# A change to a kernel

A Trainium2 kernel in raw Bass. Each change is traced through the code before it is run; then its result is given, and at the end why.

## The inputs

The reference program's inputs, by name, type and shape:

~~~text
x: float32 [32, 128, 128]
ctx_2048: float32 [32, 128, 256]
L0_attn_attn_mask: int32 [2, 256]
L0_attn_W_q: float32 [16, 128, 64]
L0_attn_W_k: float32 [16, 128, 64]
L0_attn_W_v: float32 [16, 128, 64]
L0_attn_W_o: float32 [16, 64, 128]
L0_attn_b_q: float32 [16, 64]
L0_attn_b_k: float32 [16, 64]
L0_attn_b_v: float32 [16, 64]
L0_attn_b_o: float32 [128]
L0_attn_ln_w: float32 [128]
L0_attn_ln_b: float32 [128]
L0_xattn_w_qkv: float32 [384, 128]
L0_xattn_w_proj: float32 [128, 128]
L0_xattn_b_proj: float32 [128]
L0_ffn_gate_w: float32 [8, 128]
L0_ffn_gate_proj_w: float32 [8, 256, 128]
L0_ffn_up_proj_w: float32 [8, 256, 128]
L0_ffn_down_proj_w: float32 [8, 128, 256]
~~~

## The kernel

This version passes the check below. Parts that the changes do not touch are left out, as marked.

~~~python
from contextlib import ExitStack
import concourse.bass as bass
from concourse import mybir
F32 = mybir.dt.float32
BF16 = mybir.dt.bfloat16
F16 = mybir.dt.float16
I32 = mybir.dt.int32
ALU = mybir.AluOpType
ACT = mybir.ActivationFunctionType
AX_X = mybir.AxisListType.X
P = 128
NB = 32
# ... lines 13 to 20 left out
UNITS = 4
ROWS = 32
SHIFT = 16.0
X2_SCALE = 16.0
W2_SCALE = 16.0
QKV_SCALE = X2_SCALE * W2_SCALE
KEYS2 = 2 * P
NE = 8
# ... lines 29 to 47 left out
NORM_SCALE = 256.0
W_SCALE = 256.0
H_SCALE = 16.0
Z_SCALE = 4.0
# ... lines 52 to 67 left out
def run_batches(eng, first, last, body, steps, after={}):
# ... lines 69 to 85 left out
def build(nc, x, ctx, W_q, W_k, W_v, W_o, b_q, b_k, b_v, b_o, ln_w, ln_b, w_qkv, w_proj, b_proj,
          gate_w, gate_proj_w, up_proj_w, down_proj_w, out):
    es = ExitStack()
    with es:
        def sb(name, shape, dt=F32):
            return es.enter_context(nc.sbuf_tensor(name, shape, dt))
# ... lines 92 to 100 left out
        ident = sb("ident", [P, P])
# ... lines 102 to 157 left out
        xT_hi = sb("xT_hi", [P, P], F16)
        xT_lo = sb("xT_lo", [P, P], F16)
        wqR_hi = sb("wqR_hi", [P, 4, 4, 4, E2], F16)
        wqR_lo = sb("wqR_lo", [P, 4, 4, 4, E2], F16)
        wkR_hi = sb("wkR_hi", [P, 4, 4, 4, E2], F16)
        wkR_lo = sb("wkR_lo", [P, 4, 4, 4, E2], F16)
        w2_hi = sb("w2_hi", [P, 3, P], F16)
        w2_lo = sb("w2_lo", [P, 3, P], F16)
        k_bias = sb("k_bias", [P, 1])
        keys4 = sb("keys4", [P, H, 4, E2], F16)
        q_sub = sb("q_sub", [P, 4, P], F16)
        k_sub = sb("k_sub", [P, 4, P], F16)
        q_part = sb("q_part", [P, 2, 4, P], F16)
        q_shifted = sb("q_shifted", [P, 2, 4, P], F16)
        kT2 = sb("kT2", [P, 3, 4, KEYS2], F16)
        va = sb("va", [P, 3, 2, H, ROWS])
        nmax2 = sb("nmax2", [P, 2, 4, 4])
        padded = sb("padded", [P, 4, 4, ROWS], F16)
        zn = sb("zn", [P, H, E2])
# ... lines 177 to 184 stand in the diff
        gates = sb("gates", [P, 6, NE])
        rt_e = sb("rt_e", [P, 6, NE])
        rt_a = sb("rt_a", [P, 6])
        rt_b = sb("rt_b", [P, 6])
        pair_sum = sb("pair_sum", [P, 6])
        pair_inv = sb("pair_inv", [P, 6])
        total = sb("total", [P, NB])
        topw = sb("topw", [P, NB, TOPK])
        chosen_b = sb("chosen_b", [P, NB, TOPK, NE], BF16)
# ... lines 194 to 196 left out
        slot = sb("slot", [P, NB, TOPK], I32)
        xg = sb("xg", [P, 2, 2, CAPACITY], F16)
# ... lines 199 to 202 left out
        hidden = va[:, :, :, :, :].rearrange("p a k h r -> p (a k h r)").bitcast(F16).rearrange(
# ... lines 204 to 211 left out
        ps = [es.enter_context(nc.psum_tensor(f"ps{i}", [P, 512], F32)) for i in range(8)]
# ... lines 213 to 241 left out
        sa_residual = sem("sa_residual")
        ca_stats = sem("ca_stats"); ca_mean_var = sem("ca_mean_var"); ca_var_eps = sem("ca_var_eps")
        ca_rstd = sem("ca_rstd")
        ca_bias_added = sem("ca_bias_added"); ca_norm = sem("ca_norm")
        ca_context_values = sem("ca_context_values")
        ca_xT_in_bank = sem("ca_xT_in_bank"); ca_xT_high = sem("ca_xT_high"); ca_xT_taken = sem("ca_xT_taken"); high_weights_ready = sem("high_weights_ready")
        ca_context_keys = sem("ca_context_keys"); ca_context_high = sem("ca_context_high")
        ca_keys_in_bank = sem("ca_keys_in_bank"); ca_keys_taken = sem("ca_keys_taken")
        ca_q_in_bank = sem("ca_q_in_bank"); ca_q_subgh = sem("ca_q_subgh"); ca_q_packed = sem("ca_q_packed")
        ca_k_in_bank = sem("ca_k_in_bank"); ca_k_subgh = sem("ca_k_subgh"); ca_k_packed = sem("ca_k_packed")
        ca_v_in_bank = sem("ca_v_in_bank"); ca_v_taken = sem("ca_v_taken")
# ... lines 253 to 257 left out
        ca_inverse_sums = sem("ca_inverse_sums"); ca_normalised = sem("ca_normalised")
        ca_zT_in_bank = sem("ca_zT_in_bank"); ca_zT_taken = sem("ca_zT_taken")
        ca_output = sem("ca_output"); ca_residual = sem("ca_residual")
        ff_stats = sem("ff_stats"); ff_mean_var = sem("ff_mean_var"); ff_var_eps = sem("ff_var_eps")
        ff_rstd = sem("ff_rstd")
        ff_norm = sem("ff_norm"); ff_xT_in_bank = sem("ff_xT_in_bank"); ff_xT_taken = sem("ff_xT_taken")
        ff_x_high = sem("ff_x_high"); ff_x_split = sem("ff_x_split")
        logits_in_bank = sem("logits_in_bank"); logits_taken = sem("logits_taken")
        logits_shifted = sem("logits_shifted"); gates_exp = sem("gates_exp"); routing_step = sem("routing_step")
        chosen_ready = sem("chosen_ready"); ranks_in_bank = sem("ranks_in_bank"); ranks_taken = sem("ranks_taken")
# ... lines 268 to 281 left out
        def _(sp):
# ... lines 283 to 291 left out
            sp.dma_start(raw_s[0:NE, 4, :], gate_w).then_inc(raw_s_loaded, 16)
            sp.dma_start(x_all[:, 4:NB, :], xr[:, 4:NB, :]).then_inc(x_rest_loaded, 16)
# ... lines 294 to 296 left out
            for k in range(TOPK):
                sp.dma_start(y_part[k].rearrange("(p j) d -> p j d", p=P),
                             blank[:, 0:D].bitcast(F32).unsqueeze(1).to_broadcast([P, NB, D])).then_inc(y_zeroed, 16)
# ... lines 300 to 309 left out
            sp.wait_ge(sa_z_in_bank, HALVES * NB)
# ... lines 311 to 326 left out
            sp.wait_ge(rows_scattered, 16 * NB * TOPK)
# ... lines 328 to 341 left out
        def _(pool):
            nc.gpsimd.memset(ident[:, :], 0.0).then_inc(const_filled, 1)
# ... lines 344 to 356 left out
            nc.gpsimd.iota(rev_i[:, :], pattern=[[-1, NE]], base=NE, channel_multiplier=0).then_inc(const_ready, 1)
# ... lines 358 to 363 left out
            nc.gpsimd.tensor_copy(ident_b[:, :], ident[:, :]).then_inc(const_ready, 1)
            nc.gpsimd.tensor_copy(ident_h[:, :], ident[:, :]).then_inc(const_ready, 1)
            def self_attention(b, parity, valid, steps):
                for g in steps:
                    if g == 3 and valid(2):
# ... lines 369 to 375 left out
                        nc.gpsimd.tensor_tensor(xT_lo[:, :], xT[:, :], xT_hi[:, :], ALU.subtract).then_inc(sa_x_low, 1)
                    off, u, _ = back(b, parity, g, 1, G1)
                    if valid(off):
# ... lines 379 to 381 left out
                        nc.gpsimd.tensor_tensor(pr, pr, bcast(rinv[:, u, :], P), ALU.mult).then_inc(sa_probs, 1)
                    if valid(2):
                        n = b + 2
                        if g == 0:
                            pool.wait_ge(sa_mean_var, n + 1)
                            pool.sem_inc(alone)
                            nc.gpsimd.tensor_scalar(ve[:, 0:1], mv[:, 0, 1:2], 1.0 + EPS, EPS ** 2,
                                                    ALU.mult, ALU.add).then_inc(sa_var_eps, 1)
# ... lines 390 to 397 left out
            def cross_attention(b, parity, valid, steps):
                for g in steps:
                    if g == 0 and valid(1):
                        n = b + 1
                        pool.wait_ge(context_loaded, 16 * n + 16)
                        if valid(-2):
                            pool.wait_ge(ca_values_applied, UNITS * (b - 2) + UNITS)
# ... lines 405 to 408 left out
                    if g == 1 and valid(-3):
# ... lines 410 to 412 left out
                        nc.gpsimd.tensor_scalar(ve[:, 3:4], mv[:, 3, 1:2], EPS, NORM_SCALE ** -2,
                                                ALU.add, ALU.mult).then_inc(ff_var_eps, 1)
                        pool.wait_ge(ff_var_eps, n + 1)
                        nc.gpsimd.tensor_tensor(rstd[:, 3:4], ve[:, 3:4], neg_half[:, :], ALU.pow).then_inc(ff_rstd, 1)
                        pool.wait_ge(ff_rstd, n + 1)
                        if n > 0:
                            pool.wait_ge(ff_xT_in_bank, n)
# ... lines 420 to 426 stand in the diff
                        nc.gpsimd.tensor_scalar(ve[:, 2:3], mv[:, 2, 1:2], EPS, None, ALU.add).then_inc(ca_var_eps, 1)
                        pool.wait_ge(ca_var_eps, n + 1)
                        nc.gpsimd.tensor_tensor(rstd[:, 2:3], ve[:, 2:3], neg_half[:, :], ALU.pow).then_inc(ca_rstd, 1)
                        pool.wait_ge(ca_rstd, n + 1)
                        if valid(1):
                            pool.wait_ge(ca_xT_in_bank, n)
                        nc.gpsimd.tensor_scalar(xn2[:, :], x_all[:, n, :], mv[:, 2, 0:1], rstd[:, 2:3],
                                                ALU.subtract, ALU.mult).then_inc(ca_norm, 1)
                    if g == 3 and valid(-3):
                        m = b - 3
                        pool.wait_ge(ff_norm, m + 1)
                        pool.sem_inc(alone)
                        nc.gpsimd.tensor_copy(rows_hi[:, m, :], xn3[:, :]).then_inc(ff_x_high, 1)
                        pool.wait_ge(ff_x_high, m + 1)
                        nc.gpsimd.tensor_tensor(rows_lo[:, m, :], xn3[:, :], rows_hi[:, m, :],
                                                ALU.subtract).then_inc(ff_x_split, 1)
                    if g == 3 and valid(2):
                        n = b + 2
                        pool.wait_ge(context_loaded, 16 * n + 16)
                        if valid(1):
                            pool.wait_ge(ca_keys_in_bank, n)
# ... lines 448 to 452 left out
                        nc.gpsimd.tensor_tensor(keys4[:, :, 1, :], keys, keys4[:, :, 0, :],
                                                ALU.subtract).then_inc(ca_context_keys, 1)
                    if g == 3 and valid(2):
                        n = b + 2
                        pool.wait_ge(ca_norm, n + 1)
# ... lines 458 to 466 left out
            def prepare():
# ... lines 468 to 472 left out
                nc.gpsimd.iota(row_ids, pattern=[[P, NB]], base=0, channel_multiplier=1).then_inc(blank_ready, 1)
# ... lines 474 to 495 left out
        def _(act):
# ... lines 497 to 502 left out
            for i, w in enumerate((wq, wk, wv)):
                act.wait_ge(qkv_loaded[i], 16)
                nc.scalar.activation(w1_hi[:, i, :, :], w[:, :, :], ACT.Copy, scale=W_SCALE).then_inc(w1_high_ready, 1)
            act.wait_ge(wo_loaded, 32)
            nc.scalar.activation(wo_hi[:, :, :], wo[:, :, :], ACT.Copy, scale=W_SCALE).then_inc(wo_high_ready, 1)
            def self_attention(b, parity, valid, steps):
                def copy_transposed(g):
                    off, u, _ = back(b, parity, g, 2, G1)
                    if valid(off):
                        act.wait_ge(sa_pT_in_bank, G1 * (b + off) + u + 1)
                        nc.scalar.copy(probsT[:, u, :], ps[6][:, :]).then_inc(sa_pT_taken, 1)
# ... lines 514 to 521 left out
                for g in steps:
# ... lines 523 to 529 left out
                    if g == 2 and valid(-1):
# ... lines 531 to 533 left out
                        for half in range(HALVES):
                            act.wait_ge(sa_z_in_bank, HALVES * n + half + 1)
                            nc.scalar.activation(zT_hi[:, 4 * half:4 * half + 4, :], ps[half][:, :], ACT.Copy,
                                                 scale=Z_SCALE).then_inc(sa_z_high, 1)
# ... lines 538 to 542 left out
                    if g == 3 and valid(1):
                        n, np_ = b + 1, (parity + 1) % 2
                        for half in range(2):
                            act.wait_ge(sa_projected, 6 * n + 5 + half)
                            nc.scalar.activation(v1[:, np_, 512 * half:512 * half + 512], ps[4 + half][:, :], ACT.Copy,
                                                 scale=1.0 / (X1_SCALE * W_SCALE)).then_inc(sa_v_taken, 1)
            def cross_attention(b, parity, valid, steps):
                near = 6 if valid(0) else 4
                for g in steps:
                    if g == 0 and valid(1):
                        n = b + 1
                        act.wait_ge(ca_q_in_bank, n + 1)
                        nc.scalar.activation(q_sub[:, :, :], ps[near][:, :], ACT.Identity,
                                             scale=low_q[:, 0:1]).then_inc(ca_q_subgh, 1)
                    if g == 0 and valid(-1):
                        n = b - 1
                        act.wait_ge(ca_shift_in_bank, n + 1)
                        nc.scalar.copy(q_shifted[:, n % 2, :, :], ps[5][:, :]).then_inc(ca_shifted, 1)
                    if g == 1 and valid(1):
                        n = b + 1
# ... lines 563 to 585 stand in the diff
                        if t >= 2:
                            act.wait_ge(ca_values_applied, t - 1)
# ... lines 588 to 593 stand in the diff
                        nc.scalar.copy(z_aug, ps[4][:, :]).then_inc(ca_z_taken, 1)
                    if g == 1:
                        for t, b0, n in routed(b, 1):
                            act.wait_ge(logits_shifted, t + 1)
                            nc.scalar.activation(gates[:, 0:n, :], gates[:, 0:n, :], ACT.Exp).then_inc(gates_exp, 1)
            def take_weights(e, part):
# ... lines 600 to 602 left out
                nc.scalar.activation(w_hi[:, e, tiles, :], bank[:, 0:(tiles.stop - tiles.start) * P], ACT.Copy,
                                     scale=W_SCALE).then_inc(weights_high, 1)
            run_batches(act, -1, NB - 2, self_attention, range(G1))
            run_joined(self_attention, cross_attention)
            run_batches(act, 0, NB + 2, cross_attention, range(UNITS))
            for e in range(3):
                peel(cross_attention, NB + 2 + e, range(UNITS))
# ... lines 610 to 619 left out
            for n in range(UNITS_OF_ROWS):
                l, c, e, k, first, tiles = unit_of(n)
                width = tiles * P
                for i in range(HT):
# ... lines 624 to 626 left out
                    nc.scalar.activation(silu[:, n % 2, i, 0:width], ps[i][:, 0:width], ACT.Silu,
                                         scale=1.0 / (NORM_SCALE * W_SCALE)).then_inc(silu_ready, 1)
# ... lines 629 to 635 left out
                nc.scalar.copy(h_hi[:, n % 4, :, 0:width], hT[:, n % 2, :, 0:width]).then_inc(hidden_high, 1)
        @block.vector
        def _(dve):
            dve.wait_ge(ln_transposed, 1)
            nc.vector.tensor_scalar(lnwb[:, :], ps[1][:, 0:2], X1_SCALE, None, ALU.mult).then_inc(ln_ready, 1)
            dve.wait_ge(ln_ready, 1)
            def self_attention(b, parity, valid, steps):
# ... lines 643 to 655 left out
                for g in steps:
                    if g == 3 and valid(2):
# ... lines 658 to 660 left out
                        nc.vector.tensor_scalar(xT[:, :], ps[7][:, 0:P], lnwb[:, 0:1], lnwb[:, 1:2],
                                                ALU.mult, ALU.add).then_inc(sa_xT_taken, 1)
# ... lines 663 to 672 left out
                    if g == 2 and valid(-1):
                        for half in range(HALVES):
                            dve.wait_ge(sa_z_high, HALVES * (b - 1) + half + 1)
                            nc.vector.scalar_tensor_tensor(
                                out=zT_lo[:, 4 * half:4 * half + 4, :], in0=ps[half][:, :].rearrange("p (t q) -> p t q", t=4),
                                scalar=Z_SCALE, in1=zT_hi[:, 4 * half:4 * half + 4, :], op0=ALU.mult,
                                op1=ALU.subtract).then_inc(sa_z_taken, 1)
# ... lines 680 to 695 left out
                    if valid(2):
# ... lines 697 to 705 left out
                        if g == 1:
                            dve.wait_ge(sa_rstd, n + 1)
                            nc.vector.tensor_scalar(xn[:, :], x_all[:, n, :], mv[:, 0, 0:1], rstd[:, 0:1],
                                                    ALU.subtract, ALU.mult).then_inc(sa_norm, 1)
                    if g == 3 and valid(-1):
# ... lines 711 to 713 left out
                        nc.vector.scalar_tensor_tensor(out=x_all[:, n, :], in0=ps[7][:, P:2 * P],
                                                       scalar=1.0 / (Z_SCALE * W_SCALE), in1=x_all[:, n, :],
                                                       op0=ALU.mult, op1=ALU.add).then_inc(sa_residual, 1)
            def prepare():
# ... lines 718 to 722 left out
                for i, w in enumerate((wq, wk, wv)):
                    dve.wait_ge(w1_high_ready, i + 1)
                    nc.vector.scalar_tensor_tensor(out=w1_lo[:, i, :, :], in0=w[:, :, :], scalar=W_SCALE,
                                                   in1=w1_hi[:, i, :, :], op0=ALU.mult,
                                                   op1=ALU.subtract).then_inc(w1_low_ready, 1)
            def prepare_cross():
# ... lines 729 to 734 left out
                for i, f in enumerate((E2 ** -0.5, 1.0, 1.0)):
                    nc.vector.tensor_scalar(w2_hi[:, i, :], wqkvT[:, i, :], f * W2_SCALE, None,
                                            ALU.mult).then_inc(high_weights_ready, 1)
                dve.wait_ge(high_weights_ready, 3)
                for i, f in enumerate((E2 ** -0.5, 1.0, 1.0)):
                    nc.vector.scalar_tensor_tensor(out=w2_lo[:, i, :], in0=wqkvT[:, i, :], scalar=f * W2_SCALE,
                                                   in1=w2_hi[:, i, :], op0=ALU.mult,
                                                   op1=ALU.subtract).then_inc(high_weights_ready, 1)
# ... lines 743 to 750 left out
                nc.vector.scalar_tensor_tensor(out=wo_lo[:, :, :], in0=wo[:, :, :], scalar=W_SCALE, in1=wo_hi[:, :, :],
                                               op0=ALU.mult, op1=ALU.subtract).then_inc(wo_low_ready, 1)
                dve.wait_ge(bv_wo_summed, 1)
                dve.wait_ge(row_biases_loaded, 32)
                nc.vector.tensor_scalar(gateT[:, :], ps[6][:, P:P + NE], 1.0 / NORM_SCALE, None,
                                        ALU.mult).then_inc(raw_s_taken, 1)
# ... lines 757 to 762 left out
                nc.vector.tensor_scalar(k_bias[:, :], jmask[:, 3:4], SHIFT, None, ALU.mult).then_inc(masks_ready, 1)
                dve.wait_ge(masks_ready, 2)
                dve.wait_ge(values_zeroed, 2)
            def pack(dst, part, bank):
                return nc.vector.scalar_tensor_tensor(out=dst, in0=bank, scalar=1.0 / QKV_SCALE, in1=part,
                                                      op0=ALU.mult, op1=ALU.add)
# ... lines 769 to 773 left out
            def shift(t, b0, n):
                own = slice(b0, b0 + n)
                then(nc.vector.reduce_max(rt_a[:, 0:n], logits[:, own, :], AX_X))
                nc.vector.tensor_tensor(gates[:, 0:n, :], logits[:, own, :], bcast(rt_a[:, 0:n], NE),
                                        ALU.subtract).then_inc(logits_shifted, 1)
# ... lines 779 to 806 left out
            def place(t, b0, n):
# ... lines 808 to 818 left out
                then(nc.vector.scalar_tensor_tensor(out=ov, in0=ov, scalar=float(NOWHERE), in1=rk, op0=ALU.mult, op1=ALU.add))
                then(nc.vector.tensor_tensor(ov, ov, chosen_b[:, own, :, :].rearrange("p b k e -> p b (k e)"), ALU.mult))
                then(nc.vector.reduce_sum(slot_f[:, 0:n, :], ov.rearrange("p b (k e) -> p b k e", k=TOPK), AX_X))
                nc.vector.tensor_copy(slot[:, own, :], slot_f[:, 0:n, :]).then_inc(slots_ready, 1)
            def cross_attention(b, parity, valid, steps):
                near = 6 if valid(0) else 4
                for g in steps:
                    if g == 2 and valid(-2):
# ... lines 827 to 829 left out
                        nc.vector.reciprocal(rinv2[:, :], zq[:, :, E2]).then_inc(ca_inverse_sums, 1)
                        dve.wait_ge(ca_inverse_sums, n + 1)
                        nc.vector.tensor_tensor(zn[:, :, :], zq[:, :, 0:E2], bcast(rinv2[:, :], E2),
                                                ALU.mult).then_inc(ca_normalised, 1)
# ... lines 834 to 855 stand in the diff
                        for a in range(2):
                            last = nc.vector.reduce_max(nmax2[:, b % 2, t:t + 2, l + a],
                                                        ps[a][:, :].rearrange("p (t k) -> p t k", t=2), AX_X, negate=True)
                        last.then_inc(ca_max, 1)
                    if g == 0 and valid(1):
# ... lines 861 to 864 left out
                        pack(q_part[:, n % 2, :, :], q_sub[:, :, :],
                             ps[near][:, :].rearrange("p (t q) -> p t q", t=4)).then_inc(ca_q_packed, 1)
                    if g == 0 and valid(-3):
# ... lines 868 to 870 left out
                        nc.vector.tensor_tensor(x_all[:, n, :], ps[7][:, P:2 * P], x_all[:, n, :],
                                                ALU.add).then_inc(ca_residual, 1)
                        dve.wait_ge(ca_residual, n + 1)
# ... lines 874 to 878 left out
                    if g == 0 and valid(2):
                        n = b + 2
                        dve.sem_inc(alone)
                        nc.vector.bn_stats(bst[:, 2, :], x_all[:, n, :]).then_inc(ca_stats, 1)
# ... lines 883 to 893 stand in the diff
                            dve.wait_ge(ca_shift_in_bank, b)
                        nc.vector.tensor_scalar(padded[:, :, :, 24], nmax2[:, b % 2, :, :], 1.0 / SHIFT, None,
                                                ALU.mult).then_inc(ca_max_high, 1)
                        dve.wait_ge(ca_max_high, b + 1)
# ... lines 898 to 903 stand in the diff
                        if g == 3:
                            place(t, b0, n)
                    for t, b0, n in routed(b, 1):
                        if g == 0:
# ... lines 908 to 911 left out
            run_batches(dve, -2, NB - 2, self_attention, range(G1), {-2: prepare, -1: prepare_cross})
            dve.wait_ge(sa_residual, NB - 3)
            run_joined(self_attention, cross_attention)
            dve.wait_ge(sa_residual, NB)
            run_batches(dve, 0, NB + 5, cross_attention, range(UNITS))
            def split_weights(e, part):
# ... lines 918 to 920 left out
                nc.vector.scalar_tensor_tensor(out=w_lo[:, e, tiles, :],
                                               in0=bank[:, 0:(tiles.stop - tiles.start) * P].rearrange("p (c q) -> p c q", q=P),
                                               scalar=W_SCALE, in1=w_hi[:, e, tiles, :], op0=ALU.mult,
                                               op1=ALU.subtract).then_inc(weights_split, 1)
# ... lines 925 to 929 left out
            def weigh_output(n):
# ... lines 931 to 935 left out
                nc.vector.tensor_tensor(y_sb[:, n % YB, 0:tiles, :],
                                        ps[6 + c][:, 0:tiles * D].rearrange("p (j d) -> p j d", d=D),
                                        bcast(weight, D), ALU.mult).then_inc(y_ready, 1)
# ... lines 939 to 946 left out
            for n in range(UNITS_OF_ROWS):
                l, c, e, k, first, tiles = unit_of(n)
                width = tiles * P
                for i in range(HT):
# ... lines 951 to 953 left out
                    nc.vector.scalar_tensor_tensor(out=hT[:, n % 2, i, 0:width], in0=ps[2 + i][:, 0:width],
                                                   scalar=H_SCALE / (NORM_SCALE * W_SCALE), in1=silu[:, n % 2, i, 0:width],
                                                   op0=ALU.mult, op1=ALU.mult).then_inc(hidden_ready, 1)
# ... lines 957 to 963 left out
                nc.vector.tensor_tensor(h_lo[:, n % 4, :, 0:width], hT[:, n % 2, :, 0:width], h_hi[:, n % 4, :, 0:width],
                                        ALU.subtract).then_inc(hidden_split, 1)
# ... lines 966 to 976 left out
        def _(pe):
            def mm(o, l, r, start=True, stop=True, **kw):
                return nc.tensor.matmul(o, l, r, start=start, stop=stop, **kw)
            def self_attention(b, parity, valid, steps):
                for g in steps:
                    if g == 3 and valid(2):
                        pe.wait_ge(sa_norm, b + 3)
                        if valid(-2):
                            pe.wait_ge(sa_residual, b - 1)
                        nc.tensor.transpose(ps[7][:, 0:P], xn[:, :], ident[:, :]).then_inc(sa_xT_in_bank, 1)
# ... lines 987 to 1004 left out
                    if g == 2 and valid(-1):
                        n, before = b - 1, (parity + 1) % 2
                        for half in range(HALVES):
# ... lines 1008 to 1012 left out
                            for i in range(HPG):
                                for a in range(2):
                                    h = 2 * (HPG * half + i) + a
                                    last = mm(ps[half][64 * a:64 * a + 64, i * P:(i + 1) * P],
# ... lines 1017 to 1019 left out
                    off, u, par = back(b, parity, g, 2, G1)
                    if valid(off):
# ... lines 1022 to 1025 left out
                        for i in range(HPG):
                            last = nc.tensor.transpose(ps[6][:, i * P:(i + 1) * P],
                                                       probs[:, u, i * P:(i + 1) * P], ident[:, :])
                        last.then_inc(sa_pT_in_bank, 1)
                    if g == 3 and valid(-1):
                        n = b - 1
                        pe.wait_ge(sa_z_taken, HALVES * n + HALVES)
                        if n == 0:
# ... lines 1034 to 1041 stand in the diff
                                          i == PAIRS - 1 and k == 2)
                        last.then_inc(sa_output, 1)
                    if valid(1) and g < 3:
                        n = b + 1
                        if not valid(0):
# ... lines 1047 to 1049 left out
                        for half in range(2):
# ... lines 1051 to 1055 left out
                            if g < 2:
                                for i in range(4):
                                    pair = 4 * half + i
                                    for k, (w, xs) in enumerate(parts):
# ... lines 1060 to 1075 left out
            def prepare_cross():
# ... lines 1077 to 1080 left out
                nc.tensor.transpose(ps[6][:, P:P + NE], raw_s[0:NE, 4, :], ident[0:NE, 0:NE]).then_inc(raw_s_transposed, 1)
# ... lines 1082 to 1086 left out
            def apply_values(n, u):
                pe.wait_ge(ca_exp, UNITS * n + u + 1)
                if u == 0:
                    pe.wait_ge(ca_context_values, n + 1)
                    pe.wait_ge(ca_v_taken, n + 1)
                    if n > 0:
                        pe.wait_ge(ca_z_taken, n)
                buf = 2 * ((UNITS * n + u) % 2)
                for t in (2 * (u // 2), 2 * (u // 2) + 1):
                    for k in range(2):
                        for a in range(2):
                            l = 2 * (u % 2) + a
                            last = mm(ps[4][ROWS * l:ROWS * l + ROWS, t * P:(t + 1) * P], va[:, n % 3, k, 4 * t + l, :],
                                      probsT[:, buf + a, (2 * (t % 2) + k) * P:(2 * (t % 2) + k + 1) * P],
                                      k == 0, k == 1)
                last.then_inc(ca_values_applied, 1)
            def transposed_scores(n, g):
                t = UNITS * n + g
                if g == 0:
                    pe.wait_ge(ca_shifted, n + 1)
                if t > 0:
                    pe.wait_ge(ca_exp, t)
                for t4 in (2 * (g // 2), 2 * (g // 2) + 1):
                    for k in range(2):
                        for a in range(2):
                            l = 2 * (g % 2) + a
                            r = slice(ROWS * l, ROWS * l + ROWS)
                            at = (2 * (t4 % 2) + k) * P
                            last = mm(ps[2 + a][:, at:at + P], kT2[r, n % 3, t4, k * P:(k + 1) * P],
                                      q_shifted[r, n % 2, t4, :])
                last.then_inc(ca_scores_T, 1)
            def scores(b, g):
                if g == 0:
                    pe.wait_ge(ca_keys_taken, b + 1)
                    pe.wait_ge(ca_k_packed, b + 1)
                    pe.wait_ge(ca_q_packed, b + 1)
                if g > 0 or b > 0:
                    pe.wait_ge(ca_max, UNITS * b + g)
                for i, (t, l) in enumerate(unit_heads(g)):
                    r = slice(ROWS * l, ROWS * l + ROWS)
                    last = mm(ps[i % 2][:, (i // 2) * KEYS2:(i // 2 + 1) * KEYS2], q_part[r, b % 2, t, :],
                              kT2[r, b % 3, t, :])
                last.then_inc(ca_scores, 1)
# ... lines 1130 to 1143 left out
            def transpose_weights(e, part):
# ... lines 1145 to 1147 left out
                if part == 0:
                    for i in range(HT):
                        nc.tensor.transpose(bank[:, i * P:(i + 1) * P], raw_gu[:, HT * e + i, :], ident[:, :])
                        last = nc.tensor.transpose(bank[:, (HT + i) * P:(HT + i + 1) * P], raw_gu[:, HT * (NE + e) + i, :],
                                                   ident[:, :])
                else:
                    for i in range(HT):
                        last = nc.tensor.transpose(bank[:, i * P:(i + 1) * P], raw_d[:, HT * e + i, :], ident[:, :])
                last.then_inc(weights_transposed, 1)
            def cross_attention(b, parity, valid, steps):
                n = b + 1
                near = 6 if valid(0) else 4
                for g in steps:
                    if g == 0 and valid(1):
                        pe.wait_ge(ca_xT_taken, n + 1)
                        if valid(0):
                            pe.wait_ge(ca_v_taken, b + 1)
                        else:
                            pe.wait_ge(sa_v_taken, 2 * NB)
# ... lines 1167 to 1173 stand in the diff
                        if valid(0):
                            pe.wait_ge(ca_keys_taken, b + 1)
                        for t in range(4):
                            mm(ps[5][:, t * P:(t + 1) * P], padded[:, t, :, :].rearrange("p l c -> p (l c)"),
                               ident_h[:, :], True, False)
                            last = mm(ps[5][:, t * P:(t + 1) * P], ident_h[:, :], q_part[:, (b - 1) % 2, t, :],
                                      False, True)
                        last.then_inc(ca_shift_in_bank, 1)
                    if g == 0 and valid(-3):
                        pe.wait_ge(ca_zT_taken, b - 2)
                        if valid(-4):
                            pe.wait_ge(logits_taken, b - 3)
                        for t, b0, r in routed(b - 1, 2):
                            pe.wait_ge(ranks_taken, t + 1)
                        if valid(1):
                            pe.wait_ge(ca_xT_taken, n + 1)
                        mm(ps[7][:, P:2 * P], zT2[:, :], wprojT[:, :]).then_inc(ca_output, 1)
                    if g == 1 and valid(1):
                        if valid(-1):
                            pe.wait_ge(ca_shifted, b)
                        elif valid(0):
                            pe.wait_ge(ca_keys_taken, b + 1)
                        else:
                            pe.wait_ge(sa_v_taken, 2 * NB)
# ... lines 1198 to 1204 stand in the diff
                        if valid(1):
                            pe.wait_ge(ca_q_packed, n + 1)
# ... lines 1207 to 1257 stand in the diff
            run_batches(pe, -2, NB - 2, self_attention, range(G1), {-2: prepare, -1: prepare_cross})
            run_joined(self_attention, cross_attention)
            pe.wait_ge(sa_residual, NB)
            pe.wait_ge(sa_z_taken, HALVES * NB)
            run_batches(pe, 0, NB + 2, cross_attention, range(UNITS))
            pe.wait_ge(raw_experts_loaded, 48)
            pe.wait_ge(ca_exp, UNITS * NB)
            pe.wait_ge(ca_z_taken, NB)
            for e in range(3):
                transpose_weights(e, 0)
                transpose_weights(e, 1)
                peel(cross_attention, NB + 2 + e, range(UNITS))
            transpose_weights(3, 0)
            transpose_weights(3, 1)
            def transpose_rows(l, c):
                first, tiles = CHUNKS[c]
                bank = ps[4][:, 0:tiles * P].bitcast(F16)
# ... lines 1275 to 1341 left out
~~~

## The check

Each version is built for the chip and then run in the instruction-level simulator with its race detector on. The run must end, and the outputs must be finite and agree with the reference within bounds. A version can fail by a data race, a semaphore race, a deadlock, NaN or inf, wrong values, a read of memory that it has not written, or a refusal by the build. The simulator fills memory that was never written with NaN and refuses most reads of bytes that still belong to an earlier tile.

## Change 1, to the kernel above

~~~diff
--- before.py
+++ after.py
@@ -177,8 +177,8 @@
         zT2 = sb("zT2", [P, P])
         rinv2 = sb("rinv2", [P, H])
         xn2 = sb("xn2", [P, D])
-        xT2_hi = sb("xT2_hi", [P, P], F16)
-        xT2_lo = sb("xT2_lo", [P, P], F16)
+        xT2_hi = sb("xT2_hi", [P, 2, P], F16)
+        xT2_lo = sb("xT2_lo", [P, 2, P], F16)
         xn3 = sb("xn3", [P, D])
         xT3 = sb("xT3", [P, P])
         logits = sb("logits", [P, NB, NE])
@@ -420,7 +420,7 @@
                             pool.wait_ge(ff_x_split, n)
                         nc.gpsimd.tensor_scalar(xn3[:, :], x_all[:, n, :], mv[:, 3, 0:1], rstd[:, 3:4],
                                                 ALU.subtract, ALU.mult).then_inc(ff_norm, 1)
-                    if g == 2 and valid(2):
+                    if g == 1 and valid(2):
                         n = b + 2
                         pool.wait_ge(ca_mean_var, n + 1)
                         pool.sem_inc(alone)
@@ -563,23 +563,16 @@
                         act.wait_ge(ca_k_in_bank, n + 1)
                         nc.scalar.activation(k_sub[:, :, :], ps[5][:, :], ACT.Identity, scale=low_k[:, 0:1],
                                              bias=k_bias[:, 0:1]).then_inc(ca_k_subgh, 1)
-                    if g == 2 and valid(1):
-                        n = b + 1
-                        act.wait_ge(ca_keys_in_bank, n + 1)
-                        nc.scalar.copy(kT2[:, n % 3, :, 0:P], ps[5][:, :].rearrange(
-                            "p (t k) -> p t k", t=4)).then_inc(ca_keys_taken, 1)
                     if g == 3 and valid(1):
                         n = b + 1
                         act.wait_ge(ca_v_in_bank, n + 1)
                         nc.scalar.activation(va[:, n % 3, 1, :, 0:E2], ps[near][:, 0:P].rearrange(
                             "p (h e) -> p h e", e=E2), ACT.Copy, scale=1.0 / QKV_SCALE).then_inc(ca_v_taken, 1)
-                    if g == 3 and valid(2):
-                        act.wait_ge(ca_xT_in_bank, b + 3)
-                        if valid(-3):
-                            act.wait_ge(logits_in_bank, b - 2)
-                        if valid(-2):
-                            act.wait_ge(ca_zT_in_bank, b - 1)
-                        nc.scalar.activation(xT2_hi[:, :], ps[7][:, 0:P], ACT.Copy, scale=X2_SCALE).then_inc(ca_xT_high, 1)
+                    if g == 3 and valid(1):
+                        n = b + 1
+                        act.wait_ge(ca_keys_in_bank, n + 1)
+                        nc.scalar.copy(kT2[:, n % 3, :, 0:P], ps[5][:, :].rearrange(
+                            "p (t k) -> p t k", t=4)).then_inc(ca_keys_taken, 1)
                     if valid(-1):
                         t = UNITS * (b - 1) + g
                         act.wait_ge(ca_scores_T, t + 1)
@@ -588,6 +581,11 @@
                         for a in range(2):
                             last = nc.scalar.activation(probsT[:, 2 * (t % 2) + a, :], ps[2 + a][:, :], ACT.Exp)
                         last.then_inc(ca_exp, 1)
+                    if g == 2 and valid(2):
+                        act.wait_ge(ca_xT_in_bank, b + 3)
+                        if valid(-3):
+                            act.wait_ge(ff_xT_taken, b - 2)
+                        nc.scalar.activation(xT2_hi[:, parity, :], ps[7][:, 0:P], ACT.Copy, scale=X2_SCALE).then_inc(ca_xT_high, 1)
                     if g == 0 and valid(-2):
                         n = b - 2
                         act.wait_ge(ca_values_applied, UNITS * n + UNITS)
@@ -834,22 +832,14 @@
                     if g == 2 and valid(-3):
                         n = b - 3
                         dve.wait_ge(ff_xT_in_bank, n + 1)
+                        if valid(2):
+                            dve.wait_ge(ca_xT_in_bank, b + 3)
                         nc.vector.tensor_copy(xT3[:, :], ps[7][:, 2 * P:3 * P]).then_inc(ff_xT_taken, 1)
-                    if g == 3:
-                        if valid(2):
-                            dve.wait_ge(ca_xT_high, b + 3)
-                        if valid(-3):
-                            dve.wait_ge(logits_in_bank, b - 2)
-                        if valid(-2):
-                            dve.wait_ge(ca_zT_in_bank, b - 1)
-                        if valid(2):
-                            nc.vector.scalar_tensor_tensor(out=xT2_lo[:, :], in0=ps[7][:, 0:P], scalar=X2_SCALE,
-                                                           in1=xT2_hi[:, :], op0=ALU.mult,
-                                                           op1=ALU.subtract).then_inc(ca_xT_taken, 1)
-                        if valid(-2):
-                            nc.vector.tensor_copy(zT2[:, :], ps[7][:, P:2 * P]).then_inc(ca_zT_taken, 1)
-                        if valid(-3):
-                            nc.vector.tensor_copy(logits[:, b - 3, :], ps[7][:, 3 * P:3 * P + NE]).then_inc(logits_taken, 1)
+                    if g == 1 and valid(1):
+                        n = b + 1
+                        dve.wait_ge(ca_k_subgh, n + 1)
+                        pack(kT2[:, n % 3, :, P:KEYS2], k_sub[:, :, :],
+                             ps[5][:, :].rearrange("p (t q) -> p t q", t=4)).then_inc(ca_k_packed, 1)
                     if valid(0):
                         dve.wait_ge(ca_scores, UNITS * b + g + 1)
                         (t, l), *_ = unit_heads(g)
@@ -883,11 +873,6 @@
                         dve.wait_ge(ca_stats, n + 1)
                         dve.sem_inc(alone)
                         nc.vector.bn_aggr(mv[:, 2, :], bst[:, 2, :]).then_inc(ca_mean_var, 1)
-                    if g == 1 and valid(1):
-                        n = b + 1
-                        dve.wait_ge(ca_k_subgh, n + 1)
-                        pack(kT2[:, n % 3, :, P:KEYS2], k_sub[:, :, :],
-                             ps[5][:, :].rearrange("p (t q) -> p t q", t=4)).then_inc(ca_k_packed, 1)
                     if g == 3 and valid(0):
                         dve.wait_ge(ca_max, UNITS * b + UNITS)
                         if valid(-1):
@@ -898,6 +883,19 @@
                         nc.vector.scalar_tensor_tensor(out=padded[:, :, :, 25], in0=nmax2[:, b % 2, :, :],
                                                        scalar=1.0 / SHIFT, in1=padded[:, :, :, 24], op0=ALU.mult,
                                                        op1=ALU.subtract).then_inc(ca_max_padded, 1)
+                    if g == 2 and valid(2):
+                        dve.wait_ge(ca_xT_high, b + 3)
+                        nc.vector.scalar_tensor_tensor(out=xT2_lo[:, parity, :], in0=ps[7][:, 0:P], scalar=X2_SCALE,
+                                                       in1=xT2_hi[:, parity, :], op0=ALU.mult,
+                                                       op1=ALU.subtract).then_inc(ca_xT_taken, 1)
+                    if g == 3:
+                        if valid(-3):
+                            dve.wait_ge(logits_in_bank, b - 2)
+                        if valid(-2):
+                            dve.wait_ge(ca_zT_in_bank, b - 1)
+                            nc.vector.tensor_copy(zT2[:, :], ps[7][:, P:2 * P]).then_inc(ca_zT_taken, 1)
+                        if valid(-3):
+                            nc.vector.tensor_copy(logits[:, b - 3, :], ps[7][:, 3 * P:3 * P + NE]).then_inc(logits_taken, 1)
                     for t, b0, n in routed(b, 2):
                         if g == 1:
                             weigh(t, b0, n)
@@ -1034,8 +1032,8 @@
                             pe.wait_ge(wo_low_ready, 1)
                         if valid(2):
                             pe.wait_ge(sa_xT_taken, b + 3)
-                        if not valid(1):
-                            pe.wait_ge(ca_xT_taken, 1 if valid(0) else 2)
+                        if not valid(2):
+                            pe.wait_ge(ca_xT_taken, 1 if valid(1) else 2)
                         for i in range(PAIRS):
                             for k, (z, w) in enumerate(((zT_hi, wo_hi), (zT_hi, wo_lo), (zT_lo, wo_hi))):
                                 last = mm(ps[7][:, P:2 * P], z[:, i, :], w[:, i, :], i == 0 and k == 0,
@@ -1167,7 +1165,7 @@
                         for t in range(4):
                             for k, (w, xs) in enumerate(((wqR_hi, xT2_hi), (wqR_hi, xT2_lo), (wqR_lo, xT2_hi))):
                                 last = mm(ps[near][:, t * P:(t + 1) * P], w[:, t, :, :, :].rearrange("p l a e -> p (l a e)"),
-                                          xs[:, :], k == 0, k == 2)
+                                          xs[:, n % 2, :], k == 0, k == 2)
                         last.then_inc(ca_q_in_bank, 1)
                     if g == 0 and valid(-1):
                         pe.wait_ge(ca_max_padded, b)
@@ -1198,7 +1196,7 @@
                         for t in range(4):
                             for k, (w, xs) in enumerate(((wkR_hi, xT2_hi), (wkR_hi, xT2_lo), (wkR_lo, xT2_hi))):
                                 last = mm(ps[5][:, t * P:(t + 1) * P], w[:, t, :, :, :].rearrange("p l a e -> p (l a e)"),
-                                          xs[:, :], k == 0, k == 2)
+                                          xs[:, n % 2, :], k == 0, k == 2)
                         last.then_inc(ca_k_in_bank, 1)
                     if g == 2 and valid(-2):
                         pe.wait_ge(ca_z_taken, b - 1)
@@ -1207,51 +1205,51 @@
                         for t in range(4):
                             last = nc.tensor.transpose(ps[6][:, t * P:(t + 1) * P], z_aug[:, t * P:(t + 1) * P], ident[:, :])
                         last.then_inc(ca_zq_in_bank, 1)
-                    if g == 2 and valid(1):
+                    if g == 2 and valid(-3):
+                        pe.wait_ge(ff_norm, b - 2)
+                        pe.wait_ge(ca_residual, b - 2)
+                        nc.tensor.transpose(ps[7][:, 2 * P:3 * P], xn3[:, :], ident[:, :]).then_inc(ff_xT_in_bank, 1)
+                    if g == 2 and valid(2):
+                        pe.wait_ge(ca_norm, b + 3)
+                        if not valid(0):
+                            pe.wait_ge(sa_residual, NB + b - 1)
+                        nc.tensor.transpose(ps[7][:, 0:P], xn2[:, :], ident[:, :]).then_inc(ca_xT_in_bank, 1)
+                    if g == 3 and valid(1):
+                        if valid(-2):
+                            pe.wait_ge(ca_normalised, b - 1)
+                        else:
+                            pe.wait_ge(ca_q_packed, n + 1)
+                        for k, (xs, w) in enumerate(((xT2_hi, w2_hi), (xT2_hi, w2_lo), (xT2_lo, w2_hi))):
+                            last = mm(ps[near][:, 0:P], xs[:, n % 2, :], w[:, 2, :], k == 0, k == 2)
+                        last.then_inc(ca_v_in_bank, 1)
+                    if g == 3 and valid(1):
                         pe.wait_ge(ca_context_keys, n + 1)
                         pe.wait_ge(ca_k_packed, n + 1)
                         for t in range(4):
                             last = mm(ps[5][:, t * P:(t + 1) * P],
                                       keys4[:, 4 * t:4 * t + 4, :, :].rearrange("p l a e -> p (l a e)"), ident_h[:, :])
                         last.then_inc(ca_keys_in_bank, 1)
-                    if g == 2 and valid(-3):
-                        pe.wait_ge(ff_norm, b - 2)
-                        pe.wait_ge(ca_residual, b - 2)
-                        nc.tensor.transpose(ps[7][:, 2 * P:3 * P], xn3[:, :], ident[:, :]).then_inc(ff_xT_in_bank, 1)
-                    if g == 3 and valid(1):
-                        if valid(-2):
-                            pe.wait_ge(ca_normalised, b - 1)
-                        else:
-                            pe.wait_ge(ca_q_packed, n + 1)
-                        for k, (xs, w) in enumerate(((xT2_hi, w2_hi), (xT2_hi, w2_lo), (xT2_lo, w2_hi))):
-                            last = mm(ps[near][:, 0:P], xs[:, :], w[:, 2, :], k == 0, k == 2)
-                        last.then_inc(ca_v_in_bank, 1)
+                    if valid(0):
+                        scores(b, g)
+                    if g == 0 and valid(-2):
+                        apply_values(b - 2, UNITS - 1)
+                    if valid(-1):
+                        transposed_scores(b - 1, g)
                     if g == 3:
                         if valid(-3):
                             pe.wait_ge(ff_xT_taken, b - 2)
+                        if valid(2):
+                            pe.wait_ge(ca_xT_taken, b + 3)
                         for t, b0, r in routed(b, 2):
                             rank_rows(t, b0, r)
-                        if valid(2):
-                            pe.wait_ge(ca_norm, b + 3)
-                            if not valid(0):
-                                pe.wait_ge(sa_residual, NB + b)
-                            if valid(1):
-                                pe.wait_ge(ca_xT_taken, n + 1)
-                            nc.tensor.transpose(ps[7][:, 0:P], xn2[:, :], ident[:, :]).then_inc(ca_xT_in_bank, 1)
                         if valid(-3):
                             mm(ps[7][:, 3 * P:3 * P + NE], xT3[:, :], gateT[:, :]).then_inc(logits_in_bank, 1)
                         if valid(-2):
                             pe.wait_ge(ca_normalised, b - 1)
                             nc.tensor.transpose(ps[7][:, P:2 * P], zn[:, :, :].rearrange("p h e -> p (h e)"),
                                                 ident[:, :]).then_inc(ca_zT_in_bank, 1)
-                    if valid(0):
-                        scores(b, g)
-                    if g == 0 and valid(-2):
-                        apply_values(b - 2, UNITS - 1)
-                    if valid(-1):
-                        transposed_scores(b - 1, g)
-                        if g > 0:
-                            apply_values(b - 1, g - 1)
+                    if valid(-1) and g > 0:
+                        apply_values(b - 1, g - 1)
             pe.wait_ge(const_ready, 9)
             pe.wait_ge(ln_loaded, 32)
             nc.tensor.transpose(ps[1][:, 0:2], raw_ln[:, :], ident[0:2, 0:2]).then_inc(ln_transposed, 1)
~~~

### Trace

1. Hunks in order.
 - `xT2_hi`, `xT2_lo` go from [P,P] to [P,2,P] F16.
 - Pool: the cross `ca_rstd`/`ca_norm` block moves from g==2 to g==1.
 - Activation: the `kT2[..., 0:P]` copy moves from g 2 to g 3, after the `va` copy. `xT2_hi` moves from g 3 to after the g 2 exp, gets index `parity`, and waits on `ff_xT_taken` instead of `logits_in_bank` and `ca_zT_in_bank`.
 - Vector: the `xT3` copy gains a `ca_xT_in_bank` wait. The key pack moves ahead of the g 1 reduce. `xT2_lo` moves to g 2 after the reduce. The `zT2` and `logits` copies move after it.
 - PE self-attention: `not valid(1)` becomes `not valid(2)`, and the count selector becomes `valid(1)`.
 - PE cross: reads use `xs[:, n % 2, :]`. The xn2 transpose goes to g 2 with `NB + b - 1`. The keys matmul goes to g 3. Scores precede the g 3 bank-7 block, which gains `ca_xT_taken, b + 3`. `apply_values(b-1, g-1)` comes last.

2. Space. Growth is 2 tensors × 256 B = 512 B per partition. The total cannot be formed from the printed lines. Slices `[:, parity, :]` and `[:, n % 2, :]` are [P,P] F16, the matmul operand shape used before. ps[7] is read by Activation and Vector only, both of which may read PSUM.

3. Do writer and reader meet on the same slot? Batch m is written at b = m-2 into `parity`, and read at b = m-1 as `n % 2` with n = m. If parity is b mod 2, batch 0 is written at b=-2 slot 0 and read at b=-1 slot 0; batch 17 at b=15 slot 1, read at b=16 slot 1; batch 31 at b=29 slot 1, read at b=30 slot 1. The body that computes `parity` is left out. `np_ = (parity + 1) % 2` for n = b+1 in self-attention agrees with parity following b.

4. Is a slot overwritten while it is still read? At b=5, g 2, Activation writes slot 1 with batch 7. Batch 5 was read last by the v matmul at b=4, g 3. Activation waits `ca_xT_in_bank, 8`, incremented by the transpose at b=5, g 2, later in the PE queue. The Trainium skill's TensorE page states that matmuls start and complete in program order, so those reads are over. `xT2_lo` follows through `ca_xT_high`. Batch 6, read by v at b=5, g 3, is in slot 0. Closed.

5. Bank 7, middle trip b=5. PE at g 0 writes `ca_output` after `ca_zT_taken 3`, `logits_taken 2` and `ca_xT_taken 7`; Vector reads it and raises `ca_residual` to 3. PE at g 2 waits `ca_residual, 3`, then writes 2P:3P (`ff_xT_in_bank` 3) and 0:P (`ca_xT_in_bank` 8). Vector copies `xT3` only after both counts, so no PE write overlaps it. Activation waits `ff_xT_taken, 3` before reading, and Vector reads 0:P again only after `ca_xT_high, 8`. PE at g 3 waits `ff_xT_taken, 3` and `ca_xT_taken, 8` before touching the bank. Vector then waits both `logits_in_bank, 3` and `ca_zT_in_bank, 4`, the last writes. The PSUM page treats even two reads on one bank and quadrant as a collision; the chain keeps those apart as well.

6. Bank 7, edges. b=2: `valid(-3)` is false, so the g 2 transpose lacks the residual wait. The earlier readers are the b=1 copies of 0:P, covered by `ca_xT_taken, 4` at b=2, g 0. The `zT2` copy first happens at b=2, g 3. At b=3, g 0 PE waits `ca_zT_taken, 1`. b=30: `valid(2)` is false, so `xT3` is copied after its own count, and PE waits `ff_xT_taken` before g 3 writes. b=34: no zT; the logits copy waits `logits_in_bank, 32`. Closed. The body of `rank_rows` is left out; it stays before the logits matmul, and the g 0 `ranks_taken` wait is unchanged.

7. The joined part. NB=32, and `run_batches(..., NB - 2, ...)` followed by `dve.wait_ge(sa_residual, NB - 3)` implies self b ends at 29 and the joined part starts with self b=30. Cross starts alone at 0, so it is joined at -2 and -1, with self 30 and 31 as the natural partners and self 32 trailing. Cross -2, g 2 transposes into ps[7] after `sa_residual, 29`, the last residual before self 30, g 3. Self 30, g 3 then waits `ca_xT_taken, 1`; cross -1, g 2 waits `sa_residual, 30`; self 31, g 3 waits 2; self 32 waits 2. No wait is one short, because cross 0 begins only after `pe.wait_ge(sa_residual, NB)`.

8. Can the new self 30 wait deadlock? It needs cross -2, g 2 ahead of self 30, g 3 in the PE and Vector queues. `run_joined` is not printed. Were it to run a whole self batch before a whole cross batch, PE would block on a transpose behind it. The `steps` argument on each body allows step-by-step interleaving, and the pair `NB + b - 1` with `not valid(2)` fits that order exactly. With interleaving: Vector g 0 gives `ca_mean_var 1`, Pool g 1 gives `ca_norm 1`, PE g 2 transposes, Activation and Vector finish g 2, and `ca_xT_taken` is 1 before g 3. This closes conditionally on the unseen body.

9. Cycles in a middle trip b=5. Vector g 1 now packs before its reduce: it needs `ca_k_subgh 7`, from the PE g 1 k matmul, which needs `ca_shifted 5` from Activation g 0. PE has issued nothing in g 1 that waits for the Vector g 1 reduce. Activation g 2 exp (t=18) waits `ca_values_applied, 17`, given at PE g 1 by `apply_values(4, 0)`; `transposed_scores(4, 2)` waits `ca_exp, 18`, from Activation g 1. Then `xT2_hi` follows. PE g 3 does scores before its `ca_xT_taken, 8` wait, and Vector g 2 supplies that count without needing g 3. Activation g 3 exp (t=19) waits 18, given by `apply_values(4, 1)` at g 2; moving `apply_values(4, 2)` behind the bank-7 block does not starve it. Vector g 3 padding uses `ca_shift_in_bank, 5`, given at PE g 0.

10. Bank 5 and kT2. PE g 3 keys wait `ca_k_packed, n + 1`, so the pack read is finished. Activation copies after `ca_keys_in_bank`. Next trip, both the shift matmuls and `scores` wait `ca_keys_taken, b + 1`. kT2 slot (b+1)%3 held batch b-2, whose last reader is `transposed_scores` at b-1, earlier on PE than the keys matmul. At b=-1, `ca_context_keys, 1` comes from Pool b=-2, g 3. Pool b=-1, g 3 waits `ca_keys_in_bank, 1`, which PE reaches without anything from that Pool step. No cycle. Activation takes v then keys, the PE order.

11. Earlier Pool block. Pool at b, g 1 overwrites `xn2` after `ca_xT_in_bank, n`: at b=5 that is 7, raised at b=4, g 2. Its statistic comes from Vector g 0. Could Vector's `bn_aggr` at b=6, g 0 overwrite mv[:,2] under Pool's b=5 read? Vector already waited `ca_xT_in_bank, 8` in b=5 (`valid(-3)` holds), behind `ca_norm, 8`. For b below 3 the `ca_xT_high` wait at g 2 gives the same order. The later x_all work still waits `ca_norm, n + 1`.

12. Weighing. No printed line leaves a read unordered or a count short. The riskiest new access is the pair of bank-7 reads at g 2 against PE writes; it is closed by `pe.wait_ge(ca_xT_taken, b + 3)` at g 3 and, in the joined part, by `1 if valid(1) else 2`. What remains is the unseen `run_joined` order and `parity`. The forecast is a pass.

Verdict before the run: it passes the check (chance of passing: 85 in 100).

### Result

The version passed the check.

## Why change 1 passed

A near version failed with a data race:

~~~text
PsumBankConflict: PSUM bank conflict (core 0): PE WRITE(ps7) and the earlier Activation READ(ps7) both use PSUM bank 7, partitions 0-31, and nothing orders them: the earlier instruction is Activation instruction #936 and engine PE is only synchronized with Activation instructions through #935.
Prior Instruction I-4380 : ACT Activation wait:S[ff_xT_taken]>=8 out=[dt.float16@xT2_hi_set:[[256, 128], [1, 128]]] in=[dt.float32@ps7_set:[[512, 128], [1, 128]], 0, 16, 0] func=ActivationFunctionType.Copy  update:S[ca_xT_high]++1
[cut]
~~~

From that version to this one:

~~~diff
--- before.py
+++ after.py
@@ -1239,8 +1239,8 @@
                         if valid(-3):
                             pe.wait_ge(ff_xT_taken, b - 2)
+                        if valid(2):
+                            pe.wait_ge(ca_xT_taken, b + 3)
                         for t, b0, r in routed(b, 2):
                             rank_rows(t, b0, r)
-                        if valid(2):
-                            pe.wait_ge(ca_xT_taken, b + 3)
                         if valid(-3):
                             mm(ps[7][:, 3 * P:3 * P + NE], xT3[:, :], gateT[:, :]).then_inc(logits_in_bank, 1)
~~~

The easiest place to break is bank 7 in PE step g == 3. Activation now reads `ps[7][:, 0:P]` into `xT2_hi` at g == 2 after `act.wait_ge(ff_xT_taken, b - 2)`. Vector's `xT2_lo` read follows and raises `ca_xT_taken`. PE also waits on `ff_xT_taken`, but Vector raises that count before Activation's read starts, so it cannot cover the read. `pe.wait_ge(ca_xT_taken, b + 3)` can: its increment follows `dve.wait_ge(ca_xT_high, b + 3)`.

The near version differs only in placing that wait after the `rank_rows` loop. Its message shows the read waiting `S[ff_xT_taken]>=8`, so b - 2 = 8 and b = 10. PE was synchronized only through Activation #935, while the read is #936. The message names `PE WRITE(ps7)` but its instruction is cut; likely it is the one `rank_rows` issues, since that loop is all that the wait crosses. In this version the count must be 13 before `rank_rows` starts.

The rule comes from the message: a PE write and an Activation read in one bank and partitions need an order. The Trainium skill's PSUM page states the same hazard per bank and quadrant, whatever the columns. The simulator pass settles nothing about the chip; this version there is not run.

The trace in hindsight. The forecast was right. Step 5 decided it: PE waits `ff_xT_taken, 3` and `ca_xT_taken, 8` "before touching the bank" at b = 5, and step 12 names the second wait as the closing line. Step 6 left `rank_rows` at "it stays before the logits matmul" and did not say that the loop may itself write bank 7, which makes the wait's place before the loop decisive. Steps 3, 7 and 8 rested on the left-out bodies that set `parity` and interleave `run_joined`. The pass settles that the simulated run meets no deadlock there and that the written and read slots agree well enough for the reference check.

To carry over. When a PSUM read moves earlier than other work on its bank, check that the producer engine waits, before every later write to that bank, on a count raised only after the moved read is complete: the reader's own, or one behind it as `ca_xT_taken` is here, helper loops such as `rank_rows` included. A count raised before that read begins does not cover it.
